# attn_delta: per-batch interleaving of the chunk state recurrence on the tensor and vector engines, with a finer FIR work split

A Trainium2 kernel in raw Bass, reviewed for correctness before it was run.

## The reference

~~~python
import numpy as np
import jax
import jax.numpy as jnp
def _softmax(x, axis=-1):
    return jax.nn.softmax(x, axis=axis)
def _gelu(x):
    return jax.nn.gelu(x, approximate=True)
def _silu(x):
    return jax.nn.silu(x)
def _sigmoid(x):
    return jax.nn.sigmoid(x)
def _layernorm(x, axis=-1, eps=1e-05):
    m = jnp.mean(x, axis=axis, keepdims=True)
    v = jnp.var(x, axis=axis, keepdims=True)
    return (x - m) / jnp.sqrt(v + eps)
def _scatter_add(tgt, idx, src, axis=0):
    return tgt.at[idx].add(src)
def _segment_sum(src, seg, n):
    return jax.ops.segment_sum(src, seg, n)
kernel_name = 'mk_macaron_d1_jaxref_r8_39ad1c'
def setup_inputs(seed: int=0):
    np.random.seed(seed)
    _w = jnp.asarray
    def _L0_attn_setup():
        import jax, jax.numpy as jnp
        import numpy as np
        from jax.scipy.linalg import solve_triangular
        B, L, HID, NH = (2, 128, 128, 4)
        DK = DV = 32
        CONV_K, CHUNK, FIR_S_K, FIR_L_K = (4, 32, 3, 31)
        GATE_IN = HID + 3 * DV * 4 + DV * 4
        GATE_H = 2 * DV
        def _l2norm(x):
            return x * jax.lax.rsqrt(jnp.sum(x * x, -1, keepdims=True) + 1e-06)
        def _short_conv(x, w):
            c, k = w.shape
            y = jax.lax.conv_general_dilated(x.transpose(0, 2, 1), w[:, None, :], (1,), [(k - 1, 0)], feature_group_count=c)
            return jax.nn.silu(y.transpose(0, 2, 1))
        def _fir(x, f):
            b, l, h, d = x.shape
            k = f.shape[-1]
            xf = x.transpose(0, 2, 3, 1).reshape(b, h * d, l)
            y = jax.lax.conv_general_dilated(xf, f.reshape(h * d, 1, k), (1,), [(k - 1, 0)], feature_group_count=h * d)
            return y.reshape(b, h, d, l).transpose(0, 3, 1, 2)
        def _delta_rule(q, k, v, beta, chunk=CHUNK):
            b, h, l, dk = q.shape
            dv = v.shape[-1]
            n = l // chunk
            q = _l2norm(q)
            k = _l2norm(k)
            v = v * beta[..., None]
            kb = k * beta[..., None]
            rs = lambda t: t.reshape(b, h, n, chunk, -1)
            q, k, v, kb = map(rs, (q, k, v, kb))
            A = -jnp.tril(jnp.einsum('bhncd,bhned->bhnce', kb, k), -1)
            eye = jnp.eye(chunk, dtype=q.dtype)
            T = solve_triangular(eye - A, jnp.broadcast_to(eye, A.shape), lower=True)
            u = T @ v
            w = T @ kb
            mov = lambda t: jnp.moveaxis(t, 2, 0)
            def step(S, inp):
                qi, ki, ui, wi = inp
                attn = jnp.tril(qi @ ki.transpose(0, 1, 3, 2))
                u_i = ui - wi @ S
                o_i = qi @ S + attn @ u_i
                return (S + ki.transpose(0, 1, 3, 2) @ u_i, o_i)
            S0 = jnp.zeros((b, h, dk, dv), dtype=q.dtype)
            S, o = jax.lax.scan(step, S0, (mov(q), mov(k), mov(u), mov(w)))
            o = jnp.moveaxis(o, 0, 2).reshape(b, h, l, dv)
            return (o, S)
        def _gate(hidden, branches, W1, b1, W2, b2, temp, eps_floor):
            def stats(p):
                m = p.mean(-1, keepdims=True)
                r = jnp.sqrt(jnp.clip((p * p).mean(-1, keepdims=True), 1e-08))
                mx = p.max(-1, keepdims=True)
                return jnp.concatenate([jnp.broadcast_to(m, p.shape), jnp.broadcast_to(r, p.shape), jnp.broadcast_to(mx, p.shape)], -1)
            b, l, h, d = branches[0].shape
            hb = jnp.broadcast_to(hidden[:, :, None, :], (b, l, h, hidden.shape[-1]))
            head_in = jnp.concatenate([hb] + [stats(p) for p in branches] + list(branches), -1)
            hmid = jax.nn.gelu(head_in @ W1 + b1, approximate=False)
            logits = hmid @ W2 + b2
            t = jnp.clip(temp, 0.2, 10.0)[None, None, :, None]
            w = jax.nn.softmax(logits / t, -1)
            floor = jnp.clip(eps_floor, 1e-07, 0.1)[None, None]
            w = jnp.maximum(w, floor)
            return w / w.sum(-1, keepdims=True)
        key = jax.random.key(seed)
        ks = jax.random.split(key, 16)
        s = 0.02
        inp = {'x': jax.random.normal(ks[0], (B, L, HID), jnp.float32), 'Wq': jax.random.normal(ks[1], (HID, NH * DK), jnp.float32) * s, 'Wk': jax.random.normal(ks[2], (HID, NH * DK), jnp.float32) * s, 'Wv': jax.random.normal(ks[3], (HID, NH * DV), jnp.float32) * s, 'Wb': jax.random.normal(ks[4], (HID, NH), jnp.float32) * s, 'qc_w': jax.random.normal(ks[5], (NH * DK, CONV_K), jnp.float32) * 0.5, 'kc_w': jax.random.normal(ks[6], (NH * DK, CONV_K), jnp.float32) * 0.5, 'vc_w': jax.random.normal(ks[7], (NH * DV, CONV_K), jnp.float32) * 0.5, 'gW1': jax.random.normal(ks[10], (GATE_IN, GATE_H), jnp.float32) * s, 'gb1': jnp.zeros((GATE_H,), jnp.float32), 'gW2': jax.random.normal(ks[11], (GATE_H, 4), jnp.float32) * s, 'gb2': jnp.zeros((4,), jnp.float32), 'temp': jnp.ones((NH,), jnp.float32), 'eps_floor': jnp.full((NH, 4), 0.01, jnp.float32), 'onorm_w': jnp.ones((DV,), jnp.float32), 'Wo': jax.random.normal(ks[12], (NH * DV, HID), jnp.float32) * s}
        fs = jnp.zeros((NH, DV, FIR_S_K)).at[..., -1].set(1.0)
        fl = jnp.zeros((NH, DV, FIR_L_K)).at[..., -1].set(1.0)
        inp['fir_s'] = fs + s * jax.random.normal(ks[8], fs.shape, jnp.float32)
        inp['fir_l'] = fl + s * jax.random.normal(ks[9], fl.shape, jnp.float32)
        return inp
    _L0_attn_in = _L0_attn_setup()
    def _L0_ffn_setup():
        import jax, jax.numpy as jnp
        import numpy as np
        D = 128
        N_EXP = 8
        TOP_K = 1
        key = jax.random.key(seed)
        ks = jax.random.split(key, 7)
        s = 0.02
        return {'x': jax.random.normal(ks[0], (4, 256, D), jnp.float32), 'gate_w': jax.random.normal(ks[1], (D, N_EXP), jnp.float32) * s, 'gate_b': jnp.zeros((N_EXP,), jnp.float32), 'w1': jax.random.normal(ks[2], (N_EXP, D, 4 * D), jnp.float32) * s, 'b1': jnp.zeros((N_EXP, 4 * D), jnp.float32), 'w2': jax.random.normal(ks[3], (N_EXP, 4 * D, D), jnp.float32) * s, 'b2': jnp.zeros((N_EXP, D), jnp.float32)}
    _L0_ffn_in = _L0_ffn_setup()
    _d = {'L0_attn_x': _L0_attn_in['x'], 'L0_attn_Wq': _L0_attn_in['Wq'], 'L0_attn_Wk': _L0_attn_in['Wk'], 'L0_attn_Wv': _L0_attn_in['Wv'], 'L0_attn_Wb': _L0_attn_in['Wb'], 'L0_attn_qc_w': _L0_attn_in['qc_w'], 'L0_attn_kc_w': _L0_attn_in['kc_w'], 'L0_attn_vc_w': _L0_attn_in['vc_w'], 'L0_attn_fir_s': _L0_attn_in['fir_s'], 'L0_attn_fir_l': _L0_attn_in['fir_l'], 'L0_attn_gW1': _L0_attn_in['gW1'], 'L0_attn_gb1': _L0_attn_in['gb1'], 'L0_attn_gW2': _L0_attn_in['gW2'], 'L0_attn_gb2': _L0_attn_in['gb2'], 'L0_attn_temp': _L0_attn_in['temp'], 'L0_attn_eps_floor': _L0_attn_in['eps_floor'], 'L0_attn_onorm_w': _L0_attn_in['onorm_w'], 'L0_attn_Wo': _L0_attn_in['Wo'], 'L0_ffn_gate_w': _L0_ffn_in['gate_w'], 'L0_ffn_gate_b': _L0_ffn_in['gate_b'], 'L0_ffn_w1': _L0_ffn_in['w1'], 'L0_ffn_b1': _L0_ffn_in['b1'], 'L0_ffn_w2': _L0_ffn_in['w2'], 'L0_ffn_b2': _L0_ffn_in['b2']}
    _x0 = _d['L0_attn_x']
    _d['L0_attn_x'] = jax.random.normal(jax.random.fold_in(jax.random.key(seed), 1), (2, 1024, 128), dtype=_x0.dtype)
    del _x0
    return _d
def reference(L0_attn_x, L0_attn_Wq, L0_attn_Wk, L0_attn_Wv, L0_attn_Wb, L0_attn_qc_w, L0_attn_kc_w, L0_attn_vc_w, L0_attn_fir_s, L0_attn_fir_l, L0_attn_gW1, L0_attn_gb1, L0_attn_gW2, L0_attn_gb2, L0_attn_temp, L0_attn_eps_floor, L0_attn_onorm_w, L0_attn_Wo, L0_ffn_gate_w, L0_ffn_gate_b, L0_ffn_w1, L0_ffn_b1, L0_ffn_w2, L0_ffn_b2):
    def _L0_attn_ref(x, Wq, Wk, Wv, Wb, qc_w, kc_w, vc_w, fir_s, fir_l, gW1, gb1, gW2, gb2, temp, eps_floor, onorm_w, Wo):
        import jax, jax.numpy as jnp
        import numpy as np
        from jax.scipy.linalg import solve_triangular
        B, L, HID, NH = (2, 128, 128, 4)
        DK = DV = 32
        CONV_K, CHUNK, FIR_S_K, FIR_L_K = (4, 32, 3, 31)
        GATE_IN = HID + 3 * DV * 4 + DV * 4
        GATE_H = 2 * DV
        def _l2norm(x):
            return x * jax.lax.rsqrt(jnp.sum(x * x, -1, keepdims=True) + 1e-06)
        def _short_conv(x, w):
            c, k = w.shape
            y = jax.lax.conv_general_dilated(x.transpose(0, 2, 1), w[:, None, :], (1,), [(k - 1, 0)], feature_group_count=c)
            return jax.nn.silu(y.transpose(0, 2, 1))
        def _fir(x, f):
            b, l, h, d = x.shape
            k = f.shape[-1]
            xf = x.transpose(0, 2, 3, 1).reshape(b, h * d, l)
            y = jax.lax.conv_general_dilated(xf, f.reshape(h * d, 1, k), (1,), [(k - 1, 0)], feature_group_count=h * d)
            return y.reshape(b, h, d, l).transpose(0, 3, 1, 2)
        def _delta_rule(q, k, v, beta, chunk=CHUNK):
            b, h, l, dk = q.shape
            dv = v.shape[-1]
            n = l // chunk
            q = _l2norm(q)
            k = _l2norm(k)
            v = v * beta[..., None]
            kb = k * beta[..., None]
            rs = lambda t: t.reshape(b, h, n, chunk, -1)
            q, k, v, kb = map(rs, (q, k, v, kb))
            A = -jnp.tril(jnp.einsum('bhncd,bhned->bhnce', kb, k), -1)
            eye = jnp.eye(chunk, dtype=q.dtype)
            T = solve_triangular(eye - A, jnp.broadcast_to(eye, A.shape), lower=True)
            u = T @ v
            w = T @ kb
            mov = lambda t: jnp.moveaxis(t, 2, 0)
            def step(S, inp):
                qi, ki, ui, wi = inp
                attn = jnp.tril(qi @ ki.transpose(0, 1, 3, 2))
                u_i = ui - wi @ S
                o_i = qi @ S + attn @ u_i
                return (S + ki.transpose(0, 1, 3, 2) @ u_i, o_i)
            S0 = jnp.zeros((b, h, dk, dv), dtype=q.dtype)
            S, o = jax.lax.scan(step, S0, (mov(q), mov(k), mov(u), mov(w)))
            o = jnp.moveaxis(o, 0, 2).reshape(b, h, l, dv)
            return (o, S)
        def _gate(hidden, branches, W1, b1, W2, b2, temp, eps_floor):
            def stats(p):
                m = p.mean(-1, keepdims=True)
                r = jnp.sqrt(jnp.clip((p * p).mean(-1, keepdims=True), 1e-08))
                mx = p.max(-1, keepdims=True)
                return jnp.concatenate([jnp.broadcast_to(m, p.shape), jnp.broadcast_to(r, p.shape), jnp.broadcast_to(mx, p.shape)], -1)
            b, l, h, d = branches[0].shape
            hb = jnp.broadcast_to(hidden[:, :, None, :], (b, l, h, hidden.shape[-1]))
            head_in = jnp.concatenate([hb] + [stats(p) for p in branches] + list(branches), -1)
            hmid = jax.nn.gelu(head_in @ W1 + b1, approximate=False)
            logits = hmid @ W2 + b2
            t = jnp.clip(temp, 0.2, 10.0)[None, None, :, None]
            w = jax.nn.softmax(logits / t, -1)
            floor = jnp.clip(eps_floor, 1e-07, 0.1)[None, None]
            w = jnp.maximum(w, floor)
            return w / w.sum(-1, keepdims=True)
        b, l, _ = x.shape
        q = _short_conv(x @ Wq, qc_w).reshape(b, l, NH, DK)
        k = _short_conv(x @ Wk, kc_w).reshape(b, l, NH, DK)
        v = _short_conv(x @ Wv, vc_w).reshape(b, l, NH, DV)
        beta = jax.nn.sigmoid(x @ Wb)
        tr = lambda t: t.transpose(0, 2, 1, 3)
        delta_o, _ = _delta_rule(tr(q), tr(k), tr(v), beta.transpose(0, 2, 1))
        delta_o = tr(delta_o)
        branches = [_fir(v, fir_s), _fir(v, fir_l), delta_o, v]
        w = _gate(x, branches, gW1, gb1, gW2, gb2, temp, eps_floor)
        o = sum((w[..., i:i + 1] * branches[i] for i in range(4)))
        o = o * jax.lax.rsqrt((o * o).mean(-1, keepdims=True) + 1e-05) * onorm_w
        return o.reshape(b, l, NH * DV) @ Wo
    def _L0_ffn_ref(x, gate_w, gate_b, w1, b1, w2, b2):
        import jax, jax.numpy as jnp
        import numpy as np
        D = 128
        N_EXP = 8
        TOP_K = 1
        b, s, d = x.shape
        xf = x.reshape(-1, d)
        logits = xf @ gate_w + gate_b
        pb = jax.nn.softmax(logits, axis=-1)
        _, idx = jax.lax.top_k(pb, TOP_K)
        sel = jnp.any(idx[:, :, None] == jnp.arange(N_EXP)[None, None, :], axis=1)
        weights = pb * sel
        def expert_step(acc, params):
            w1e, b1e, w2e, b2e, wgt = params
            h = jax.nn.gelu(xf @ w1e + b1e, approximate=False)
            y = h @ w2e + b2e
            return (acc + wgt[:, None] * y, None)
        out0 = jnp.zeros_like(xf)
        out, _ = jax.lax.scan(expert_step, out0, (w1, b1, w2, b2, weights.T))
        return out.reshape(b, s, d)
    x = L0_attn_x
    x = x + 0.5 * _L0_ffn_ref(_layernorm(x, axis=-1), L0_ffn_gate_w, L0_ffn_gate_b, L0_ffn_w1, L0_ffn_b1, L0_ffn_w2, L0_ffn_b2)
    x = x + _L0_attn_ref(_layernorm(x, axis=-1), L0_attn_Wq, L0_attn_Wk, L0_attn_Wv, L0_attn_Wb, L0_attn_qc_w, L0_attn_kc_w, L0_attn_vc_w, L0_attn_fir_s, L0_attn_fir_l, L0_attn_gW1, L0_attn_gb1, L0_attn_gW2, L0_attn_gb2, L0_attn_temp, L0_attn_eps_floor, L0_attn_onorm_w, L0_attn_Wo)
    x = x + 0.5 * _L0_ffn_ref(_layernorm(x, axis=-1), L0_ffn_gate_w, L0_ffn_gate_b, L0_ffn_w1, L0_ffn_b1, L0_ffn_w2, L0_ffn_b2)
    return x
_drawn_inputs = setup_inputs
def setup_inputs(seed=0):
    import zlib
    import numpy as np
    out = dict(_drawn_inputs(seed))
    spreads = {'L0_attn_gb1': (0.0, 0.8),
     'L0_attn_gb2': (0.0, 0.8),
     'L0_attn_temp': (1.0, 0.6),
     'L0_attn_eps_floor': (0.009999999776482582, 0.6),
     'L0_attn_onorm_w': (1.0, 0.2),
     'L0_ffn_gate_b': (0.0, 0.549),
     'L0_ffn_b1': (0.0, 0.8),
     'L0_ffn_b2': (0.0, 0.493)}
    factors = {'L0_attn_Wb': 8.0,
     'L0_attn_fir_s': 24.648,
     'L0_attn_gW1': 8.0,
     'L0_attn_gW2': 8.0,
     'L0_ffn_gate_w': 3.214,
     'L0_ffn_w1': 6.261,
     'L0_ffn_w2': 5.692}
    for name, (base, spread) in spreads.items():
        noise = np.random.default_rng([zlib.crc32(name.encode()), seed]).standard_normal(out[name].shape)
        drawn = base * np.exp(spread * noise) if base else spread * noise
        out[name] = jnp.asarray(drawn.astype(out[name].dtype))
    for name, factor in factors.items():
        out[name] = (out[name] * factor).astype(out[name].dtype)
    return out
~~~

## The kernel before

This version passed the check below.

Parts that the change does not touch are left out, as marked.

~~~python
from contextlib import ExitStack
import concourse.bass as bass
from concourse import mybir
F32 = mybir.dt.float32
I32 = mybir.dt.int32
ALU = mybir.AluOpType
ACT = mybir.ActivationFunctionType
AX = mybir.AxisListType
P = 128
BANK = 512
LN_EPS = 1e-5
class Steps:
    def __init__(self, sem):
        self.sem, self.n = sem, 0
class Chain:
    def __init__(self, eng, steps):
        self.eng, self.steps, self.sem = eng, steps, steps.sem
    @property
    def n(self):
        return self.steps.n
    def link(self, ins):
        self.steps.n += 1
# ... lines 23 to 29 left out
def moe_ffn(nc, rep, cst, mem, banks, NT, NE, F, load=None, make_masks=None, products=None, finish=None):
    D = P
    FC = F // P
    MAXT = NT + NE - 1
    groups = [(g, min(4, MAXT - g)) for g in range(0, MAXT, 4)]
    X, b1T, a = mem["X"], mem["b1T"], mem["a"]
    XN, XNT = mem["XN"], mem["XNT"]
    xsort, ysort = mem["xsort"][rep], mem["ysort"]
    NB = 4
    FIRST = 2
    HEAD = MAXT % NB + NB
    ident, before, ones, gw, gb = cst["ident"], cst["before"], cst["ones"], cst["gw"], cst["gb"]
    with ExitStack() as ctx:
        def sb(name, shape, dt=F32):
            return ctx.enter_context(nc.sbuf_tensor(f"{name}_{rep}", shape, dt))
        def sem(name):
            return ctx.enter_context(nc.semaphore(f"{name}_{rep}"))
# ... lines 47 to 87 left out
        Y = sb("Y", [P, MAXT, D])
        G = sb("G", [P, NT, D])
# ... lines 90 to 114 left out
        NC = NT // 4
# ... lines 116 to 127 left out
        with nc.Block() as block:
# ... lines 129 to 168 left out
            def _(pe):
# ... lines 170 to 174 left out
                for t in range(NT):
                    pe.wait_ge(xn_ready, t + 1)
                    if t % 4 == 0 and t >= 8:
                        pe.wait_ge(xnT_ready, t // 4 - 1)
                    tr = pe.transpose(pT[t // 4 % 2][:, t % 4 * P:(t % 4 + 1) * P], xr[:, t, 0:D], ident[:])
# ... lines 180 to 184 left out
                pe.wait_ge(onehot_ready, 1)
                pe.matmul(pRank[:, 0:NT * NE], before[:], onehot[:], start=True, stop=True)
                pe.matmul(pTot[:, 0:NT * NE], ones[:], onehot[:], start=True, stop=True).then_inc(ranks_done, 1)
                if rep == 0:
                    products(pe)
# ... lines 190 to 199 left out
                def up(t, s):
# ... lines 201 to 205 left out
                    for j in range(FC):
                        mm = pe.matmul(pH[s % 2][:, j * P:(j + 1) * P], w1s[:, s, j * P:(j + 1) * P],
                                       xT[:, bass.ds(t, 1), :], start=True, stop=True)
                    mm.then_inc(h_psum, 1)
                def tile_products(t, s):
                    if isinstance(t, int) and FIRST + t < len(groups):
                        sorted_group(FIRST + t)
                    if exists(t + 1):
# ... lines 214 to 218 left out
                    for j in range(FC):
                        mm = pe.matmul(pY[s % 2][:, 0:D], hT[:, s % 2, j, :], W2[:, bass.ds(e, 1), j, :],
                                       start=(j == 0), stop=(j == FC - 1))
                    mm.then_inc(y_psum, 1)
                for c in range(FIRST):
                    sorted_group(c)
# ... lines 225 to 242 left out
            def _(ve):
# ... lines 244 to 252 left out
                for t in range(NT):
                    ve.tensor_scalar(xr[:, t, 0:D], X[:, t, :], mv[:, t, 0:1], rstd[:, t:t + 1],
                                     ALU.subtract, ALU.mult).then_inc(xn_ready, 1)
                def ebc(ap):
                    return ap.unsqueeze(2).to_broadcast([P, NT, NE])
# ... lines 258 to 261 left out
                ch.step(ve.tensor_reduce(mx[:], lg[:], AX.X, ALU.max))
                ve.tensor_tensor(lg[:], lg[:], ebc(mx[:]), ALU.subtract).then_inc(shifted, 1)
                ve.wait_ge(exp_done, 1)
                ch.step(ve.tensor_reduce(den[:], ex[:], AX.X, ALU.add))
# ... lines 266 to 277 left out
                C = cum[:, 1:1 + NE * NT].rearrange("p (e t) -> p e t", t=NT)
                ends, starts = C[:, :, NT - 1], cum[:, 0:NE * NT].rearrange("p (e t) -> p e t", t=NT)[:, :, 0]
                ch.step(ve.tensor_tensor(cnt[:], ends, starts, ALU.subtract))
                ch.step(ve.tensor_tensor(over[:], cnt[:].unsqueeze(2).to_broadcast([P, NE, NT]),
                                         cst["tilestart"][:].unsqueeze(1).to_broadcast([P, NE, NT]), ALU.is_gt))
                ch.step(ve.tensor_reduce(ntile[:], over[:], AX.X, ALU.add))
                ch.step(ve.memset(tend[:, 0:1], 0.0))
                ch.step(ve.tensor_tensor_scan(tend[:, 1:1 + NE], ntile[:], zero[:, 0:NE], 0.0, ALU.add, ALU.add))
                ch.step(ve.scalar_tensor_tensor(goff[:], tend[:, 0:NE], float(P), starts, ALU.mult, ALU.subtract))
                ch.step(ve.tensor_tensor(base[:], C, tot[:], ALU.subtract))
                ch.step(ve.tensor_tensor(base[:], base[:], goff[:].unsqueeze(2).to_broadcast([P, NE, NT]), ALU.add))
                ch.step(ve.tensor_tensor(slot[:], pRank[:, 0:NT * NE].rearrange("p (t e) -> p t e", e=NE),
# ... lines 290 to 309 left out
                def around(t, s):
                    if isinstance(t, int) and FIRST + t < len(groups):
                        take_group(FIRST + t)
                    if exists(t + NB - 1):
# ... lines 314 to 337 left out
def layernorm(ve, gp, X, XN, t, ch, var_ready, rstd_ready, xn_ready, neghalf, NT):
    if ve is not None:
# ... lines 340 to 347 left out
        for n in range(NT):
            ve.tensor_scalar(XN[:, n, :], X[:, n, :], t["mv"][:, n, 0:1], t["rstd"][:, n:n + 1],
                             ALU.subtract, ALU.mult).then_inc(xn_ready, 1)
    if gp is not None:
        gp.wait_ge(var_ready, 1)
        gp.tensor_tensor(t["rstd"][:], t["vare"][:], neghalf[:, 0:1].to_broadcast([P, NT]), ALU.pow)\
          .then_inc(rstd_ready, 1)
def attn_project(nc, cst, mem, banks, B, L, NH):
    NT, NG, TB = B * L // P, B * L // BANK, 4
    DK = P // NH
    X, XN, XNT = mem["X"], mem["XN"], mem["XNT"]
    QT, KT, KBT, K, KB, V, VB, VP = (mem[n] for n in ("QT", "KT", "KBT", "K", "KB", "V", "VB", "VP"))
    ident = cst["ident"]
    TAPS, PAD = cst["convw"].shape[2], VP.shape[2] - L
    with ExitStack() as ctx:
        def sb(name, shape, dt=F32):
            return ctx.enter_context(nc.sbuf_tensor(f"a_{name}", shape, dt))
        def sem(name):
            return ctx.enter_context(nc.semaphore(f"a_{name}"))
        ln = {"stats": sb("stats", [P, NT, 6]), "mv": sb("mv", [P, NT, 2]), "vare": sb("vare", [P, NT]), "rstd": sb("rstd", [P, NT])}
        PRE = [sb(f"PRE{w}", [P, B, TAPS - 1 + L]) for w in range(2)]
        CV = [sb(f"CV{w}", [P, B, L]) for w in range(2)]
        Q = sb("Q", [P, NT, P])
        KR = sb("KR", [P, NT, P])
        SQ = [sb("SQ0", [P, NT, P]), XN]
# ... lines 373 to 391 left out
        raw_dst = [Q, KR, V]
        raw_src = [QT[:], KT[:], None]
        ring = banks[2:6]
        raw_ring = [banks[i] for i in (0, 1, 6, 7)]
        with nc.Block() as block:
            @block.tensor
            def _(pe):
                for t in range(NT):
                    pe.wait_ge(xn_ready, t + 1)
                    if t % TB == 0 and t >= 2 * TB:
                        pe.wait_ge(xnT_ready, t // TB - 1)
                    tr = pe.transpose(banks[t // TB % 2][:, t % TB * P:(t % TB + 1) * P], XN[:, t, :], ident[:])
                    if t % TB == TB - 1:
                        tr.then_inc(xnT_psum, 1)
                for w in range(2):
                    for c in range(NG):
# ... lines 408 to 412 left out
                        pe.matmul(ring[i % 4][:], cst["wqkv"][:, w, :], XNT[:, c * BANK:(c + 1) * BANK],
                                  start=True, stop=True).then_inc(proj_psum, 1)
                for t in range(NT):
                    mm = pe.matmul(banks[7][:, t * NH:(t + 1) * NH], XNT[:, t * P:(t + 1) * P], cst["wb"][:], start=True, stop=True)
                mm.then_inc(beta_psum, 1)
                def raw(w):
                    for g in range(NG):
# ... lines 420 to 435 left out
                for c in range(NG):
                    pe.wait_ge(proj_taken, NG + c + 1)
                    for k in range(TAPS - 1, -1, -1):
                        back = TAPS - 1 - k
                        skip = back if c * BANK % L == 0 else 0
                        mm = pe.matmul(ring[c][:, skip:], cst["wvk"][:, k, :], XNT[:, c * BANK + skip - back:(c + 1) * BANK - back],
                                       start=(back == 0), stop=(k == 0), skip_group_check=True)
                    mm.then_inc(proj_psum, 1)
                    if c == 1:
                        pe.wait_ge(xnT_ready, NG)
# ... lines 446 to 460 left out
            def _(act):
# ... lines 462 to 476 left out
                def raw(w):
                    for g in range(NG):
# ... lines 479 to 481 left out
                        act.activation(raw_dst[w][:, g * TB:(g + 1) * TB, :], psum, ACT.Copy).then_inc(raw_taken, 1)
                silu(0, QT)
                for c in range(NG):
                    act.wait_ge(proj_psum, 2 * NG + c + 1)
# ... lines 486 to 496 left out
                root(1)
                for w, dst in enumerate((QT, KT, KBT)):
                    for g in range(NG):
                        act.wait_ge(nT_psum, w * NG + g + 1)
# ... lines 501 to 548 left out
                    ve.tensor_scalar(ss[:, w, :, :], ss[:, w, :, :], 1e-6, None, ALU.add).then_inc(ss_ready, 1)
                    ve.wait_ge(rn_ready, w + 1)
                    ch.step(ve.reciprocal(rn[:, w, :, :], rn[:, w, :, :]))
                    if w == 1:
                        ve.wait_ge(beta_ready, 1)
                        ve.tensor_tensor(rb[:], rn[:, 1, :, :], beta[:], ALU.mult).then_inc(rb_ready, 1)
                    ve.tensor_tensor(heads(dst[:]), heads(src[:]), bc(rn[:, w, :, :]), ALU.mult).then_inc(norm_ready, 1)
                normalise(0)
                normalise(1)
def attn_delta(nc, cst, mem, banks, B, L, NH):
    C = 32
    NT, TB, DK = B * L // P, 4, P // NH
    CT = P // C
    TH = NT // B
    NG = NT // TB
    QT, KT, KBT, K, KB, VB, VP = (mem[n] for n in ("QT", "KT", "KBT", "K", "KB", "VB", "VP"))
    FS, FL, DEL = (mem[n] for n in ("FS", "FL", "DEL"))
    PAD = VP.shape[2] - L
    NL = 4
    STEPS = NL * NG
    KL = cst["firl"].shape[1]
    POOL_TAPS = 22
    with ExitStack() as ctx:
        def sb(name, shape, dt=F32):
            return ctx.enter_context(nc.sbuf_tensor(f"d_{name}", shape, dt))
        def sem(name):
            return ctx.enter_context(nc.semaphore(f"d_{name}"))
        ATP = sb("ATP", [P, NG, BANK])
        TP = sb("TP", [P, NG, BANK])
        TMP = sb("TMP", [P, 2, BANK])
        TT = sb("TT", [P, 2, BANK])
        BD = sb("BD", [P, 4, TB * NH, P])
        WT = sb("WT", [P, NT * P])
        UT = TMP
        U = sb("U", [P, NT, P])
        SB = sb("SB", [P, B, P])
        FLP = mem["XN"][:].rearrange("p (b t) c -> p b (t c)", b=B)
        TAP = sb("TAP", [P, L])
        bd_zero, sb_zero = sem("bd_zero"), sem("sb_zero")
        at_psum, at_ready = sem("at_psum"), sem("at_ready")
        t_ready = sem("t_ready")
        bd_ready = sem("bd_ready")
        tt_psum, tt_ready = sem("tt_psum"), sem("tt_ready")
# ... lines 592 to 596 left out
        m_psum, m_ready = sem("m_psum"), sem("m_ready")
        ws_psum = sem("ws_psum")
        u_ready = sem("u_ready")
        s_psum, s_ready = sem("s_psum"), sem("s_ready")
        o_psum, o_taken = sem("o_psum"), sem("o_taken")
        fir_step, pool_fir = sem("fir_step"), sem("pool_fir")
        def spread_dst(slot, a):
            return BD[a * C:(a + 1) * C, slot, :, a * C:(a + 1) * C]
        M = [BD[:, 2, :, :], BD[:, 3, :, :]] + [m[:].rearrange("p g (s c) -> p (g s) c", c=P) for m in (ATP, TP)]
        def blocks(ap):
            return ap.rearrange("p (s n) -> p s n", n=C)
        def all_blocks(ap):
            return blocks(ap).unsqueeze(2).to_broadcast([P, TB * NH, CT, C])
        def product(pe, bank, lhs, slot):
            for t in range(TB):
                for a in range(NH):
                    mm = pe.matmul(bank[a * C:(a + 1) * C, t * P:(t + 1) * P], lhs(t, a), BD[:, slot, t * NH + a, :], start=True, stop=True)
            return mm
        def o_bank(b, t):
            return banks[4 + 2 * b + t % 2]
        with nc.Block() as block:
            @block.tensor
            def _(pe):
                for g in range(NG):
                    if g >= 2:
                        pe.wait_ge(at_ready, g - 1)
                    for t in range(TB):
                        for c in range(CT):
                            for h in range(NH):
                                rows, cols = slice(h * DK, (h + 1) * DK), slice((g * TB + t) * P + c * C, (g * TB + t) * P + (c + 1) * C)
                                mm = pe.matmul(banks[6 + g % 2][h * C:(h + 1) * C, t * P + c * C:t * P + (c + 1) * C],
                                               KT[rows, cols], KBT[rows, cols], start=True, stop=True)
                    mm.then_inc(at_psum, 1)
                def transposes(i):
                    pe.wait_ge(t_ready, i + 1)
# ... lines 632 to 658 left out
                def scores(g):
                    for h in range(NH):
                        n = g * NH + h
                        rows = slice(h * DK, (h + 1) * DK)
                        if n >= 2:
                            pe.wait_ge(m_ready, n - 1)
                        for t in range(TB):
                            cols = slice((g * TB + t) * P, (g * TB + t + 1) * P)
                            mm = pe.matmul(banks[4 + n % 2][:, t * P:(t + 1) * P], KT[rows, cols], QT[rows, cols], start=True, stop=True)
                        mm.then_inc(m_psum, 1)
                transposes(STEPS)
                pe.wait_ge(t_ready, NG + STEPS)
# ... lines 671 to 673 left out
                    if g + 1 < NG:
                        transposes(i + 1)
                    pe.wait_ge(bd_ready, i + 1)
                    if g >= 1:
                        pe.wait_ge(wt_ready, g)
                        pe.wait_ge(ut_ready, g)
                    if g >= 2:
                        pe.wait_ge(u0_ready, g - 1)
                    product(pe, banks[6], lambda t, a: VB[:, g * TB + t, a * DK:(a + 1) * DK], g % 2).then_inc(ut_psum, 1)
                    product(pe, banks[7], lambda t, a: KB[:, g * TB + t, a * DK:(a + 1) * DK], g % 2).then_inc(wt_psum, 1)
                    if g > 0:
                        u0(g - 1)
                u0(NG - 1)
                pe.wait_ge(u0_ready, NG)
                pe.wait_ge(m_ready, NG * NH)
                pe.wait_ge(wt_ready, NG)
                pe.wait_ge(sb_zero, 1)
                def intra(b, t, h):
                    tile = b * TH + t
                    return pe.matmul(o_bank(b, t)[:, h * DK:(h + 1) * DK], M[tile // TB][:, tile % TB * NH + h, :],
                                     U[:, tile, h * DK:(h + 1) * DK], start=False, stop=True, skip_group_check=True)
                for n in range(L // C):
                    c, t = n % CT, n // CT
                    rows = slice(c * C, (c + 1) * C)
                    for b in range(B):
                        cols = slice((b * TH + t) * P + c * C, (b * TH + t) * P + (c + 1) * C)
                        i = n * B + b
                        if n > 0:
                            pe.wait_ge(s_ready, i - B + 1)
                        pe.matmul(banks[b][rows, 0:P], WT[:, cols], SB[:, b, :], start=True, stop=True).then_inc(ws_psum, 1)
                        if c == 0 and t >= 2:
                            pe.wait_ge(o_taken, (t - 2) * B + b + 1)
                        pe.matmul(o_bank(b, t)[rows, 0:P], QT[:, cols], SB[:, b, :], start=True, stop=True)
                        if t > 0:
                            mm = intra(b, t - 1, c)
                            if c == CT - 1:
                                mm.then_inc(o_psum, 1)
                    for b in range(B):
                        tile, i = b * TH + t, n * B + b
                        pe.wait_ge(u_ready, i + 1)
                        pe.matmul(banks[2 + b][:, 0:P], K[rows, tile, :], U[rows, tile, :], start=(n == 0),
                                  stop=(n == L // C - 1), skip_group_check=True).then_inc(s_psum, 1)
                for b in range(B):
                    for h in range(NH):
                        mm = intra(b, TH - 1, h)
                    mm.then_inc(o_psum, 1)
            @block.scalar
            def _(act):
                for g in range(NG):
                    act.wait_ge(at_psum, g + 1)
                    act.activation(ATP[:, g, :], banks[6 + g % 2][:], ACT.Copy, scale=-1.0).then_inc(at_ready, 1)
                act.wait_ge(bd_zero, 1)
                for i in range(STEPS):
                    act.wait_ge(t_ready, i + 1)
                    if i >= 2:
                        act.wait_ge(z_psum, i - 1)
                    for a in range(NH):
                        cp = act.activation(spread_dst(i % 2, a), blocks(TP[a * C:(a + 1) * C, i % NG, :]), ACT.Copy)
                    cp.then_inc(bd_ready, 1)
                    act.wait_ge(tt_psum, i + 1)
                    if i >= 2:
                        act.wait_ge(tz_psum, i - 1)
                    act.activation(TT[:, i % 2, :], banks[2 + i % 2][:], ACT.Copy).then_inc(tt_ready, 1)
                for g in range(NG):
# ... lines 738 to 741 left out
                    else:
                        act.wait_ge(wt_psum, g - 1)
                    for a in range(CT):
                        cp = act.activation(spread_dst(g % 2, a), blocks(banks[2 + i % 2][a * C:(a + 1) * C, :]), ACT.Copy)
                    cp.then_inc(bd_ready, 1)
                    act.wait_ge(wt_psum, g + 1)
                    act.activation(WT[:, g * BANK:(g + 1) * BANK], banks[7][:], ACT.Copy).then_inc(wt_ready, 1)
                for t in range(TH):
                    for b in range(B):
                        act.wait_ge(o_psum, t * B + b + 1)
                        act.activation(DEL[:, b * TH + t, :], o_bank(b, t)[:, 0:P], ACT.Copy).then_inc(o_taken, 1)
            @block.gpsimd
            def _(gp):
                gp.memset(BD[:, 0:2, :, :].rearrange("p s m c -> p (s m c)"), 0.0).then_inc(bd_zero, 1)
                gp.memset(SB[:], 0.0).then_inc(sb_zero, 1)
                f = cst["firl"]
                n = 0
                for k in range(POOL_TAPS):
                    for b in range(B):
                        lag = KL - 1 - k
                        src, coef = VP[:, b, PAD - lag:PAD - lag + L], f[:, k:k + 1].to_broadcast([P, L])
                        if n > 0:
                            gp.wait_ge(pool_fir, n)
                        gp.tensor_tensor(FLP[:, b, :] if k == 0 else TAP[:], src, coef, ALU.mult).then_inc(pool_fir, 1)
                        n += 1
                        if k > 0:
                            gp.wait_ge(pool_fir, n)
                            gp.tensor_tensor(FLP[:, b, :], FLP[:, b, :], TAP[:], ALU.add).then_inc(pool_fir, 1)
                            n += 1
            @block.vector
            def _(ve):
                ch = Chain(ve, cst["dve_steps"])
                H = L // 2
                pieces = [(b, slice(o, o + H)) for b in range(B) for o in (0, H)]
                taps = [(FS, cst["firs"], 0, k) for k in range(cst["firs"].shape[1])] + \
                       [(FL, cst["firl"], POOL_TAPS, k) for k in range(POOL_TAPS, KL)]
                steps = [(tap, piece) for tap in taps for piece in pieces]
                done = [0]
                def fir(count):
                    for (dst, f, first, k), (b, part) in steps[done[0]:done[0] + count]:
                        start = PAD - (f.shape[1] - 1 - k) + part.start
                        src = VP[:, b, start:start + H]
                        if k == first:
                            ve.tensor_scalar(dst[:, b, part], src, f[:, k:k + 1], None, ALU.mult).then_inc(fir_step, 1)
                        else:
                            ve.wait_ge(fir_step, done[0] - len(pieces) + 1)
                            ve.scalar_tensor_tensor(dst[:, b, part], src, f[:, k:k + 1], dst[:, b, part], ALU.mult, ALU.add).then_inc(fir_step, 1)
                        done[0] += 1
                def stacked(ap):
                    return ap.unsqueeze(1).to_broadcast([P, TB * CT, C])
                for g in range(NG):
                    ve.wait_ge(at_ready, g + 1)
                    tmp = TMP[:, g % 2, :]
                    if g >= 2:
                        ve.wait_ge(t_ready, g - 1)
# ... lines 797 to 802 left out
                    ve.tensor_tensor(TP[:, i % NG, :], TP[:, i % NG, :], banks[4 + i % 2][:], ALU.add).then_inc(t_ready, 1)
                for i in range(STEPS):
                    ve.wait_ge(z_psum, i + 1)
                    if i >= 2:
                        ve.wait_ge(tz_psum, i - 1)
                    mask = cst["quarter"][:, i // NG, :].rearrange("p (a n) -> p a n", n=C).unsqueeze(1).to_broadcast([P, TB * NH, CT, C])
                    ve.tensor_tensor(BD[:, 2 + i % 2, :, :].rearrange("p s (a n) -> p s a n", n=C), all_blocks(banks[i % 2][:]), mask, ALU.mult).then_inc(z_ready, 1)
                    if i > 0:
                        add(i - 1)
                add(STEPS - 1)
                def take_u0(g):
                    ve.wait_ge(u0_psum, g + 1)
                    ve.tensor_copy(U[:, g * TB:(g + 1) * TB, :], banks[g % 2][:].rearrange("p (t c) -> p t c", c=P)).then_inc(u0_ready, 1)
                def mask_scores(g):
                    if g == NG - 1:
                        ve.wait_ge(tt_psum, STEPS + NG)
                    for h in range(NH):
                        n = g * NH + h
                        ve.wait_ge(m_psum, n + 1)
                        ve.tensor_tensor(M[g].rearrange("p (t h) c -> p t h c", h=NH)[:, :, h, :], banks[4 + n % 2][:].rearrange("p (t c) -> p t c", c=P),
                                         cst["mmask"][:].unsqueeze(1).to_broadcast([P, TB, P]), ALU.mult).then_inc(m_ready, 1)
                        fir(1)
                ve.wait_ge(tz_psum, STEPS)
                for g in range(NG):
                    mask_scores(g)
                    ve.wait_ge(ut_psum, g + 1)
                    if g >= 2:
                        ve.wait_ge(u0_psum, g - 1)
                    ve.tensor_copy(UT[:, g % 2, :], banks[6][:]).then_inc(ut_ready, 1)
                    if g > 0:
                        take_u0(g - 1)
                take_u0(NG - 1)
                ve.wait_ge(u0_ready, NG)
                for n in range(L // C):
                    c, t = n % CT, n // CT
                    rows = slice(c * C, (c + 1) * C)
                    for b in range(B):
                        tile, i = b * TH + t, n * B + b
                        ve.wait_ge(ws_psum, i + 1)
                        ve.tensor_tensor(U[rows, tile, :], U[rows, tile, :], banks[b][rows, 0:P], ALU.subtract).then_inc(u_ready, 1)
                    for b in range(B):
                        i = n * B + b
                        ve.wait_ge(s_psum, i + 1)
                        ve.tensor_tensor(SB[:, b, :], banks[2 + b][:, 0:P], cst["blk"][:], ALU.mult).then_inc(s_ready, 1)
                    fir(1)
                fir(len(steps) - done[0])
                ve.wait_ge(fir_step, len(steps))
                ve.wait_ge(pool_fir, B * (2 * POOL_TAPS - 1))
                ve.tensor_tensor(FL[:], FL[:], FLP, ALU.add)
def attn_mix(nc, cst, mem, banks, B, L, NH):
    NT, NG, TB, DK = B * L // P, B * L // BANK, 4, P // NH
    NB, NP = 4, NH // 2
    X, XNT, V, VP, FS, FL, DEL = (mem[n] for n in ("X", "XNT", "V", "VP", "FS", "FL", "DEL"))
    PAD = VP.shape[2] - L
    R = 2 * NB * NH
    ident = cst["ident"]
    with ExitStack() as ctx:
        def sb(name, shape, dt=F32):
            return ctx.enter_context(nc.sbuf_tensor(f"m_{name}", shape, dt))
        def sem(name):
            return ctx.enter_context(nc.semaphore(f"m_{name}"))
        FSt, FLt = sb("FSt", [P, NT, P]), sb("FLt", [P, NT, P])
        DELT = sb("DELT", [P, NT * P])
        SQ = sb("SQ", [P, 2, NB, TB, P])
        SQM = sb("SQM", [P, TB, P])
        ms = sb("ms", [P, NT, NB, NH])
        ST = sb("ST", [P, NT, 2, NB, NH])
        STT = sb("STT", [R, NT * P])
        G = sb("G", [P, 2, NP, BANK])
# ... lines 872 to 874 left out
        MIX = sb("MIX", [P, NT, P])
        TMP = sb("TMP", [P, TB, P])
        PM = sb("PM", [P, 2, TB, P])
        PT = sb("PT", [P, TB, P])
        os_ = sb("os", [P, NT, NH])
        ro = sb("ro", [P, NT, NH])
        OT = sb("OT", [P, 2, BANK])
# ... lines 882 to 902 left out
        def tiles(c):
            return slice(c * TB, (c + 1) * TB)
        with nc.Block() as block:
            @block.tensor
            def _(pe):
# ... lines 908 to 924 left out
                def gate(c):
                    cols = slice(c * BANK, (c + 1) * BANK)
                    pe.wait_ge(tr_taken, 3 * c + 3)
                    for hp in range(NP):
                        if hp == 1 and c + 1 < NG:
                            stats(c + 1)
                        if hp == 1 and c > 0:
                            logits(c - 1)
                        i = c * NP + hp
                        bank = banks[4 + i % 4]
                        if i >= 4:
                            pe.wait_ge(gelu_ready, i - 3)
                        pe.matmul(bank[:], cst["w1x"][:], XNT[:, cols], start=True, stop=False)
                        for br in range(NB):
                            pe.matmul(bank[:], cst["wbr"][:, br, hp, :], by_chan(br, c), start=False, stop=False)
                        pe.wait_ge(st_taken, c + 1)
                        pe.matmul(bank[:], cst["wst"][:, hp, :], STT[:, cols], start=False, stop=True).then_inc(gate_psum, 1)
                def logits(c):
                    pe.wait_ge(gelu_ready, (c + 1) * NP)
                    if c >= 1:
                        pe.wait_ge(logit_read, c)
                    for t in range(TB):
                        for hp in range(NP):
                            o = t * NH * NB + hp * 2 * NB
                            mm = pe.matmul(banks[3][:, o:o + 2 * NB], G[:, c % 2, hp, t * P:(t + 1) * P], cst["w2bd"][:], start=True, stop=True)
                    mm.then_inc(logit_psum, 1)
                def output(c):
                    pe.wait_ge(o_ready, c + 1)
# ... lines 953 to 961 left out
                    for t in range(TB):
                        mm = pe.matmul(banks[0][:, t * P:(t + 1) * P], OT[:, c % 2, t * P:(t + 1) * P], cst["wo"][:], start=True, stop=True)
                    mm.then_inc(out_psum, 1)
                branches(0)
                branches(1)
# ... lines 967 to 975 left out
            def _(act):
# ... lines 977 to 990 left out
                def roots(c):
                    act.wait_ge(ms_ready, c + 1)
                    act.activation(ST[:, tiles(c), 0, :, :].rearrange("p t b h -> p t (b h)"), ms[:, tiles(c), :, :].rearrange("p t b h -> p t (b h)"),
                                   ACT.Sqrt).then_inc(rms_ready, 1)
                def rows(c):
                    act.wait_ge(st_psum, c + 1)
                    act.activation(STT[:, c * BANK:(c + 1) * BANK], banks[2][0:R, :], ACT.Copy).then_inc(st_taken, 1)
# ... lines 998 to 1019 left out
                roots(0)
                rows(0)
                branches(2)
                roots(1)
                branches(3)
                roots(2)
                roots(3)
                rows(1)
                gelu(0)
                rows(2)
                exp(0)
                gelu(1)
                mix_square(0)
                rows(3)
                exp(1)
                gelu(2)
# ... lines 1036 to 1065 left out
            def _(ve):
# ... lines 1067 to 1080 left out
                def logits(c):
# ... lines 1082 to 1089 left out
                    ch.step(ve.tensor_reduce(m, l, AX.X, ALU.max))
                    ve.tensor_tensor(l, l, by_row(m), ALU.subtract).then_inc(shifted, 1)
                def mix(c):
                    e = ex[:, tiles(c), :, :].rearrange("p t h b -> p (t h) b")
# ... lines 1094 to 1104 left out
                    M = MIX[:, tiles(c), :]
# ... lines 1106 to 1115 left out
                def normalise(c):
                    ve.wait_ge(ro_ready, c + 1)
                    ve.wait_ge(mix_ready, c + 1)
                    M = MIX[:, tiles(c), :]
# ... lines 1120 to 1138 left out
def attn_consts(nc, stack, cst, a, banks, NH):
    C, DK, NB, NP = 32, P // NH, 4, NH // 2
    HID = P
    U_ = a["L0_attn_gW1"].shape[1]
    def sb(name, shape, dt=F32):
        return stack.enter_context(nc.sbuf_tensor(f"c_{name}", shape, dt))
    def sem(name):
        return stack.enter_context(nc.semaphore(f"c_{name}"))
# ... lines 1147 to 1154 left out
    NLOAD = [0]
    def load(sp):
# ... lines 1157 to 1179 left out
        for h in range(NH):
            rows, cols = slice(h * DK, (h + 1) * DK), slice(h % 2 * U_, (h % 2 + 1) * U_)
            for k, dst in enumerate((wm, wr, wx)):
                ld(dst[rows, :, h // 2, cols], stat[k])
            ld(wbr[rows, :, h // 2, cols], gw1[HID + 3 * NB * DK:, :].rearrange("(b d) u -> d b u", b=NB))
    def make_masks(gp):
        n = [0]
        def sel_(dst, src, op, base, pattern, cm, last=False):
# ... lines 1188 to 1190 left out
            n[0] += 1
        gp.memset(cst["blk"][:], 1.0)
        gp.memset(cst["quarter"][:], 0.0)
        gp.memset(full[:], 0.0)
# ... lines 1195 to 1207 left out
        sel_(v, v, ALU.is_ge, DK - 1, [[0, 64], [DK, NH]], -1)
        v = cst["blk"][:].rearrange("p (b c) -> p b c", c=C)
        sel_(v, v, ALU.is_ge, 0, [[-C, 4], [0, C]], 1)
        sel_(v, v, ALU.is_ge, C - 1, [[C, 4], [0, C]], -1)
        sel_(cst["mmask"][:], cst["blk"][:], ALU.is_ge, 0, [[1, P]], -1)
        v = full[:, 0, :].rearrange("p (b c) -> p b c", c=2)[:, :, 1]
        sel_(v, v, ALU.is_equal, 0, [[-2, P // 2]], 1)
# ... lines 1215 to 1259 left out
def program(nc, a):
    x, out = a["L0_attn_x"], a["out"]
    B, L, D = x.shape
    NT = B * L // P
    NE, _, F = a["L0_ffn_w1"].shape
    FC = F // P
    MAXT = NT + NE - 1
    NH = a["L0_attn_Wb"].shape[1]
    with ExitStack() as ctx:
        def sb(name, shape, dt=F32):
            return ctx.enter_context(nc.sbuf_tensor(name, shape, dt))
        def sem(name):
            return ctx.enter_context(nc.semaphore(name))
        banks = [ctx.enter_context(nc.psum_tensor(f"bank{i}", [P, BANK], F32)) for i in range(8)]
        X = sb("X", [P, NT, D])
        XN = sb("XN", [P, NT, D])
        XNT = sb("XNT", [P, NT * P])
# ... lines 1277 to 1291 left out
        xsort = [nc.dram_tensor(f"xsort{i}", (MAXT * P, D + 1), F32, kind="Internal").ap() for i in range(2)]
        ysort = nc.dram_tensor("ysort", ((NT + MAXT) * P, D), F32, kind="Internal").ap()
# ... lines 1294 to 1297 left out
        pad = start.enter_context(nc.sbuf_tensor("pad", [P, MAXT, D + 1], F32))
# ... lines 1299 to 1301 left out
        with nc.Block() as block:
# ... lines 1303 to 1320 left out
            def _(gp):
# ... lines 1322 to 1329 left out
                gp.affine_select(out=cst["ident"][:], in_=cst["ident"][:], compare_op=ALU.not_equal, fill=1.0,
                                 base=0, pattern=[[-1, P]], channel_multiplier=1).then_inc(consts, 1)
                gp.iota(pad[:, :, D], [[P, MAXT]], base=NT * P, channel_multiplier=1, allow_small_or_imprecise_dtypes=True).then_inc(consts, 1)
                gp.affine_select(out=cst["before"][:], in_=cst["ones"][:], compare_op=ALU.is_gt, fill=0.0,
                                 base=0, pattern=[[1, P]], channel_multiplier=-1).then_inc(consts, 1)
# ... lines 1335 to 1341 left out
        with ExitStack() as attn:
            PAD = a["L0_attn_fir_l"].shape[2] - 1
            def ab(name, shape):
                mem[name] = attn.enter_context(nc.sbuf_tensor(name, shape, F32))
# ... lines 1346 to 1350 left out
            with ExitStack() as delta:
                def db(name, shape):
                    mem[name] = delta.enter_context(nc.sbuf_tensor(name, shape, F32))
# ... lines 1354 to 1361 left out
_INS = ['L0_attn_x', 'L0_attn_Wq', 'L0_attn_Wk', 'L0_attn_Wv', 'L0_attn_Wb', 'L0_attn_qc_w', 'L0_attn_kc_w',
# ... lines 1363 to 1365 left out
def kernel(**inputs):
# ... lines 1367 to 1371 left out
    for name in _INS:
        v = np.ascontiguousarray(inputs[name])
        arrays["in_" + name] = v
        aps[name] = nc.dram_tensor("in_" + name, v.shape, mybir.dt.from_np(v.dtype), kind="ExternalInput").ap()
    aps["out"] = nc.dram_tensor("out_0", inputs['L0_attn_x'].shape, F32, kind="ExternalOutput").ap()
# ... lines 1377 to 1380 left out
~~~

## The change

The sequential delta-rule recurrence is reordered so that the two batches run half a step out of phase. While one batch waits for the vector engine, the tensor engine has the other batch's matmuls to run. The vector engine's FIR work is cut into quarter-length pieces, so that two short pieces fill the gaps of every step. Two of the long filter's taps also move from GpSimd to the vector engine.

~~~diff
--- before.py
+++ after.py
@@ -566,9 +566,10 @@
     PAD = VP.shape[2] - L
     NL = 4
     STEPS = NL * NG
     KL = cst["firl"].shape[1]
-    POOL_TAPS = 22
+    STEPS_S = L // C
+    POOL_TAPS = 20
     with ExitStack() as ctx:
         def sb(name, shape, dt=F32):
             return ctx.enter_context(nc.sbuf_tensor(f"d_{name}", shape, dt))
         def sem(name):
@@ -691,29 +692,39 @@
                 def intra(b, t, h):
                     tile = b * TH + t
                     return pe.matmul(o_bank(b, t)[:, h * DK:(h + 1) * DK], M[tile // TB][:, tile % TB * NH + h, :],
                                      U[:, tile, h * DK:(h + 1) * DK], start=False, stop=True, skip_group_check=True)
-                for n in range(L // C):
+                def w_state(b, n):
                     c, t = n % CT, n // CT
-                    rows = slice(c * C, (c + 1) * C)
-                    for b in range(B):
-                        cols = slice((b * TH + t) * P + c * C, (b * TH + t) * P + (c + 1) * C)
-                        i = n * B + b
-                        if n > 0:
-                            pe.wait_ge(s_ready, i - B + 1)
-                        pe.matmul(banks[b][rows, 0:P], WT[:, cols], SB[:, b, :], start=True, stop=True).then_inc(ws_psum, 1)
-                        if c == 0 and t >= 2:
-                            pe.wait_ge(o_taken, (t - 2) * B + b + 1)
-                        pe.matmul(o_bank(b, t)[rows, 0:P], QT[:, cols], SB[:, b, :], start=True, stop=True)
-                        if t > 0:
-                            mm = intra(b, t - 1, c)
-                            if c == CT - 1:
-                                mm.then_inc(o_psum, 1)
-                    for b in range(B):
-                        tile, i = b * TH + t, n * B + b
-                        pe.wait_ge(u_ready, i + 1)
-                        pe.matmul(banks[2 + b][:, 0:P], K[rows, tile, :], U[rows, tile, :], start=(n == 0),
-                                  stop=(n == L // C - 1), skip_group_check=True).then_inc(s_psum, 1)
+                    cols = slice((b * TH + t) * P + c * C, (b * TH + t) * P + (c + 1) * C)
+                    if n > 0:
+                        pe.wait_ge(s_ready, n * B + b - B + 1)
+                    pe.matmul(banks[b][c * C:(c + 1) * C, 0:P], WT[:, cols], SB[:, b, :], start=True, stop=True).then_inc(ws_psum, 1)
+                def outputs(b, n):
+                    c, t = n % CT, n // CT
+                    cols = slice((b * TH + t) * P + c * C, (b * TH + t) * P + (c + 1) * C)
+                    if c == 0 and t >= 2:
+                        pe.wait_ge(o_taken, (t - 2) * B + b + 1)
+                    pe.matmul(o_bank(b, t)[c * C:(c + 1) * C, 0:P], QT[:, cols], SB[:, b, :], start=True, stop=True)
+                    if t > 0:
+                        mm = intra(b, t - 1, c)
+                        if c == CT - 1:
+                            mm.then_inc(o_psum, 1)
+                def add_state(b, n):
+                    c, t = n % CT, n // CT
+                    rows, tile = slice(c * C, (c + 1) * C), b * TH + t
+                    pe.wait_ge(u_ready, n * B + b + 1)
+                    pe.matmul(banks[2 + b][:, 0:P], K[rows, tile, :], U[rows, tile, :], start=(n == 0),
+                              stop=(n == STEPS_S - 1), skip_group_check=True).then_inc(s_psum, 1)
+                for n in range(STEPS_S):
+                    w_state(0, n)
+                    if n > 0:
+                        add_state(1, n - 1)
+                    outputs(0, n)
+                    add_state(0, n)
+                    w_state(1, n)
+                    outputs(1, n)
+                add_state(1, STEPS_S - 1)
                 for b in range(B):
                     for h in range(NH):
                         mm = intra(b, TH - 1, h)
                     mm.then_inc(o_psum, 1)
@@ -770,10 +781,10 @@
                             n += 1
             @block.vector
             def _(ve):
                 ch = Chain(ve, cst["dve_steps"])
-                H = L // 2
-                pieces = [(b, slice(o, o + H)) for b in range(B) for o in (0, H)]
+                H = L // 4
+                pieces = [(b, slice(o, o + H)) for b in range(B) for o in range(0, L, H)]
                 taps = [(FS, cst["firs"], 0, k) for k in range(cst["firs"].shape[1])] + \
                        [(FL, cst["firl"], POOL_TAPS, k) for k in range(POOL_TAPS, KL)]
                 steps = [(tap, piece) for tap in taps for piece in pieces]
                 done = [0]
@@ -820,9 +831,9 @@
                         n = g * NH + h
                         ve.wait_ge(m_psum, n + 1)
                         ve.tensor_tensor(M[g].rearrange("p (t h) c -> p t h c", h=NH)[:, :, h, :], banks[4 + n % 2][:].rearrange("p (t c) -> p t c", c=P),
                                          cst["mmask"][:].unsqueeze(1).to_broadcast([P, TB, P]), ALU.mult).then_inc(m_ready, 1)
-                        fir(1)
+                        fir(2)
                 ve.wait_ge(tz_psum, STEPS)
                 for g in range(NG):
                     mask_scores(g)
                     ve.wait_ge(ut_psum, g + 1)
@@ -832,20 +843,25 @@
                     if g > 0:
                         take_u0(g - 1)
                 take_u0(NG - 1)
                 ve.wait_ge(u0_ready, NG)
-                for n in range(L // C):
-                    c, t = n % CT, n // CT
+                def subtract(b, n):
+                    c, tile = n % CT, b * TH + n // CT
                     rows = slice(c * C, (c + 1) * C)
-                    for b in range(B):
-                        tile, i = b * TH + t, n * B + b
-                        ve.wait_ge(ws_psum, i + 1)
-                        ve.tensor_tensor(U[rows, tile, :], U[rows, tile, :], banks[b][rows, 0:P], ALU.subtract).then_inc(u_ready, 1)
-                    for b in range(B):
-                        i = n * B + b
-                        ve.wait_ge(s_psum, i + 1)
-                        ve.tensor_tensor(SB[:, b, :], banks[2 + b][:, 0:P], cst["blk"][:], ALU.mult).then_inc(s_ready, 1)
+                    ve.wait_ge(ws_psum, n * B + b + 1)
+                    ve.tensor_tensor(U[rows, tile, :], U[rows, tile, :], banks[b][rows, 0:P], ALU.subtract).then_inc(u_ready, 1)
+                def state(b, n):
+                    ve.wait_ge(s_psum, n * B + b + 1)
+                    ve.tensor_tensor(SB[:, b, :], banks[2 + b][:, 0:P], cst["blk"][:], ALU.mult).then_inc(s_ready, 1)
+                for n in range(STEPS_S):
+                    subtract(0, n)
+                    if n > 0:
+                        state(1, n - 1)
                     fir(1)
+                    state(0, n)
+                    subtract(1, n)
+                    fir(1)
+                state(1, STEPS_S - 1)
                 fir(len(steps) - done[0])
                 ve.wait_ge(fir_step, len(steps))
                 ve.wait_ge(pool_fir, B * (2 * POOL_TAPS - 1))
                 ve.tensor_tensor(FL[:], FL[:], FLP, ALU.add)
~~~

## The check

The check is the build for the chip, then a run in the instruction-level simulator with its race detector on. The run must end, and the outputs must be finite and agree with the reference within bounds. The ways it can end:

A. it passes
B. a data race: two accesses to the same memory (SBUF, PSUM or DRAM) that nothing orders, a PSUM bank conflict among them
C. a semaphore race: a wait that different increments can meet, or an increment or clear that is not ordered with a wait and can change what the wait sees
D. deadlock or hang: instructions wait on each other for ever, whether the build finds the cycle, the simulator stops, or the run times out
E. NaN or inf turns up in an output or on the way
F. wrong values: finite, but they differ from the reference by more than the check allows
G. a read of memory that was never written or still holds another tile's data, or an access out of bounds
H. the build refuses the kernel: no space, an operand or instruction that the hardware rules do not allow, or a check of the builder such as low-precision accumulation
I. the chip stops the program with an error

## The review, before the run

Shapes: B=2, L=1024, C=32, so STEPS_S=32, CT=4, TH=8, NG=4 and NH=4.

**Semaphore order in the recurrence.** All four counters use index n·2+b, so increments must still come in that order.
- PE issues w(0,0), add(0,0), w(1,0), w(0,1), add(1,0), add(0,1), w(1,1), and so on. `ws_psum` and `s_psum` each count (0,0), (1,0), (0,1), (1,1).
- DVE issues sub(0,0), state(0,0), sub(1,0), sub(0,1), state(1,0), state(0,1), sub(1,1). `u_ready` and `s_ready` count in the same order.
- One engine increments each counter, so no wait can be met by a foreign increment.
- The trailing `add_state(1, STEPS_S - 1)` and `state(1, STEPS_S - 1)` pair up, and each counter ends at 64.

**Deadlock, trip n.**
- w(0,n) needs `s_ready` ≥ 2n−1, which is state(0,n−1) from the previous DVE trip.
- sub(0,n) needs w(0,n).
- add(1,n−1) needs `u_ready` ≥ 2n, which is sub(1,n−1) from the previous trip.
- state(1,n−1) needs add(1,n−1).
- add(0,n) needs sub(0,n), and state(0,n) needs add(0,n).
- w(1,n) needs `s_ready` ≥ 2n, which is state(1,n−1), issued before state(0,n).
- sub(1,n) needs w(1,n). There is no cycle.

**SB.** state(b,n) overwrites what w_state and outputs(b,n) read. In both batches outputs(b,n) precedes add_state(b,n) on PE, and state waits for that add's `s_psum`. The Trainium skill's TensorE page says matmuls complete in program order, so the read is finished. This is the closest spacing in the change: outputs(0,n) now sits directly before add_state(0,n). The old code relied on the same ordering.

**PSUM banks 0 and 1.** w(b,n+1) waits for state(b,n), which follows sub(b,n) on DVE. The earlier read of `banks[b]` is therefore over.

**PSUM banks 2 and 3.** add(b,n+1) overwrites what state(b,n) reads. PE has already passed w(b,n+1), whose `s_ready` wait covers state(b,n). When DVE reads bank 2 or 3, PE is on another bank. `start=(n == 0)` still opens each accumulation once.

**Output banks 4 to 7.** Per batch, the order of writes is unchanged. `o_psum` still rises b=0 then b=1 for each t, including the final loop. The `o_taken` wait `(t - 2) * B + b + 1` matches ACT's order, and the `o_psum` it depends on was raised in an earlier chunk.

**U.** intra(b,t−1,c) reads all rows of the previous tile. outputs(0,n) follows add(0,n−1), and outputs(1,n) follows add(1,n−1), which sits earlier in trip n. Both adds waited on `u_ready`, so the last subtraction of the tile is complete.

**FIR counts.** There are now 8 pieces, and 3+11 taps give 112 steps.
- `mask_scores` takes 16·2=32, the recurrence takes 32·2=64, and `fir(len(steps) - done[0])` takes the last 16.
- The wait `done[0] - len(pieces) + 1` is d−7, exactly the previous tap of the same piece.
- Steps inside one `fir(2)` touch different pieces.
- Four slices of 256 cover L, and VP offsets stay within PAD+L.

**Pool taps.** Pool does k=0..19 and DVE does k=20..30. The first DVE tap matches `k == first`, so FL is initialised by the multiply. Pool increments 2·39=78, and the final wait `B * (2 * POOL_TAPS - 1)` is 78. FLP is complete before the last add.

**Build and numerics.** No tile, semaphore or dtype is added. `subtract` has one SBUF input and one PSUM input, so no quadrant mismatch between SBUF inputs arises. The changed split of the FIR sum only alters fp32 rounding.

**Least trusted place:** the interleaved PE sequence around `add_state(1, n - 1)`, since it carries SB, U and bank 3 hazards together. Each one is closed above.

Chances: A 93%, B 3%, C 1%, D 1%, E 0.3%, F 1%, G 0.3%, H 0.3%, I 0.1%.

Forecast: A

## The result

The version passed the check.

## Which parts matter

Each of these was run through the same check:

- the change without its part at lines 695 to 715 (from `for n in range(L // C):`) of the kernel before: passed the check
- the change without its part at lines 836 to 848 (from `for n in range(L // C):`) of the kernel before: passed the check

## Why

It passed, and both partial runs passed: the new vector order with the old tensor order, and the new tensor order with the old vector order. Neither reordering depends on the other. Both keep the per-counter order (0,n), (1,n), (0,n+1), and every wait on these four counters stays computed from `n * B + b`.

**No cycle between the engines.** In tensor code order, trip n holds `w_state(0, n)`, `add_state(1, n - 1)`, `outputs(0, n)`, `add_state(0, n)`, `w_state(1, n)`, `outputs(1, n)`. The vector trip holds `subtract(0, n)`, `state(1, n - 1)`, `state(0, n)`, `subtract(1, n)`. `w_state(1, n)` needs `s_ready` at 2n, which `state(1, n - 1)` supplies. That needs `add_state(1, n - 1)`, which precedes `w_state(1, n)` on the tensor engine. Had that add alone been placed after `w_state(1, n)`, `add_state(0, n)` would have raised `s_psum` to 2n in its place, and `state(1, n - 1)` would have passed its wait and read `banks[3]` before the matmul it needs (not run).

**Counters that mean one thing.** `s_ready` has one writer, the vector engine. Had `state(0, n)` been put before `state(1, n - 1)` there, it would have been increment 2n. `w_state(1, n)` could then have passed before `SB[:, 1, :]` was rewritten (not run).

**SB.** `state(b, n)` waits on `ve.wait_ge(s_psum, n * B + b + 1)`. On the tensor engine, the matmuls of `w_state(b, n)` and `outputs(b, n)` that read SB come before the one that raises this count. An `outputs(0, n)` moved after `add_state(0, n)` could have read SB while the vector engine replaced it (not run).

**PSUM.** Banks 2 and 3 are read by `state` and written again by the next `add_state` of the same batch. Between them on the tensor engine stands the `w_state` of that batch, whose `s_ready` wait covers the read. Bank b is rewritten only after that same wait, and on the vector engine `subtract(b, n)` precedes `state(b, n)`.

**U.** For t > 0, `intra(b, t - 1, c)` reads all rows of the finished tile. The last subtraction of that tile was already awaited by `add_state(b, n - 1)` or an earlier one, which stands before `outputs(b, n)`.

**FIR.** Eight pieces and 3 + 11 vector taps make 112 steps: 32 in `mask_scores`, 64 in the recurrence, 16 at the end. The wait `done[0] - len(pieces) + 1` reaches step d−8, the previous tap of the same piece. `range(0, L, H)` had to replace `(0, H)`; kept with quarter pieces, the old pair would have left half of each batch of FS and FL unwritten (not run). `POOL_TAPS` drives the GpSimd loop, the vector tap list and the final wait, so all moved together: 2 · (40 − 1) = 78 increments.

With the vector part left out, the old loop issues 32 steps instead of 64, and `fir(len(steps) - done[0])` takes the remaining 48. The total does not depend on placement.

The evidence does not show that the new order is faster. The tap split, the piece length and `fir(2)` were not left out singly. Which single wait is indispensable was not tested.

## On a chip

Whether two more taps on the vector engine pay off is open: the Trainium skill's SBUF page says a vector instruction with two SBUF inputs contends with GpSimd instructions that read SBUF, and the FIR runs on both engines at once. The absence of PSUM bank conflicts rests on the semaphore waits in the code; no chip run is shown.

## The review in hindsight

The forecast was right. The step that decided it was listing both engines' issue order and showing that all four counters rise in the order (0,n), (1,n), followed by the dependency walk through trip n that found no cycle. The FIR count (112 steps, 32 + 64 + 16) and the GpSimd count (78) also follow from the code.

The bank 2 and 3 argument was the most delicate and it holds. For batch 1, `add_state(1, n)` is issued one trip later than `add_state(0, n)`, yet `w_state(1, n + 1)` still stands before `add_state(1, n + 1)`, as the review says.

It found no fault where there was none. What it did not do was check the two reorderings against each other's old version. The partial runs show that each passes the check alone.

## What to carry to other kernels

When a two-engine recurrence is interleaved across batches, write out each engine's issue order and confirm that every shared counter still rises in the order its wait formula assumes. Then check that no engine waits for something that needs a later instruction of its own. For a buffer updated in place, find the last reader on the other engine and confirm that it comes no later than the instruction that signals the writer, and that the engine completes the two in that order, as it does for matmuls. When work is cut into smaller pieces, recount the steps and check that the distance in the same-piece wait follows the new number of pieces.
